# A change to a kernel

A Trainium2 kernel in raw Bass. Each change is traced through the code before it is run; then its result is given, and at the end why.

## The inputs

The reference program's inputs, by name, type and shape:

~~~text
x: float32 [2, 256, 128]
ctx_1024: float32 [2, 512, 128]
mask_BxS2_ff1: float32 [2, 512]
mask_SxS2_bk0: bool [256, 512]
mask_BxS2_ik1: int32 [2, 512]
L0_xattn_w_q: float32 [16, 128, 64]
L0_xattn_w_k: float32 [16, 128, 64]
L0_xattn_w_v: float32 [16, 128, 64]
L0_xattn_w_o: float32 [1024, 128]
L0_xattn_b_o: float32 [128]
L0_ffn_tile_sigs: float32 [8, 128]
L0_ffn_W: float32 [8, 128, 128]
L0_ffn_b: float32 [8, 128]
L1_xattn_Wq: float32 [128, 128]
L1_xattn_Wk: float32 [128, 128]
L1_xattn_Wv: float32 [128, 128]
L1_xattn_Wo: float32 [128, 128]
L1_ffn_Wq: float32 [128, 128]
L1_ffn_bq: float32 [128]
L1_ffn_Wk: float32 [128, 128]
L1_ffn_bk: float32 [128]
L1_ffn_Wv: float32 [128, 128]
L1_ffn_bv: float32 [128]
L1_ffn_Wo: float32 [128, 128]
L1_ffn_bo: float32 [128]
L1_ffn_ln1_g: float32 [128]
L1_ffn_ln1_b: float32 [128]
L1_ffn_ln2_g: float32 [128]
L1_ffn_ln2_b: float32 [128]
L1_ffn_gate_w: float32 [128, 8]
L1_ffn_gate_b: float32 [8]
L1_ffn_W1: float32 [8, 128, 512]
L1_ffn_b1: float32 [8, 512]
L1_ffn_W2: float32 [8, 512, 128]
L1_ffn_b2: float32 [8, 128]
L2_xattn_ln_gamma: float32 [128]
L2_xattn_ln_beta: float32 [128]
L2_xattn_w_q: float32 [128, 1024]
L2_xattn_w_kv: float32 [128, 2048]
L2_xattn_w_out: float32 [1024, 128]
L2_xattn_b_out: float32 [128]
L2_xattn_gate: float32 [1]
L2_ffn_weight: float32 [128, 128]
L2_ffn_bias: float32 [128]
L2_ffn_delta_w: float32 [128, 4]
L2_ffn_delta_act: float32 [1]
L3_xattn_Wq: float32 [128, 128]
L3_xattn_bq: float32 [128]
L3_xattn_Wk: float32 [128, 128]
L3_xattn_bk: float32 [128]
L3_xattn_Wv: float32 [128, 128]
L3_xattn_bv: float32 [128]
L3_ffn_attention_mask: float32 [4, 1, 512, 512]
L3_ffn_position_ids: int32 [4, 512]
L3_ffn_router_w: float32 [128, 1]
L3_ffn_router_b: float32 [1]
L3_ffn_wq: float32 [128, 128]
L3_ffn_wk: float32 [128, 128]
L3_ffn_wv: float32 [128, 128]
L3_ffn_wo: float32 [128, 128]
L3_ffn_w1: float32 [128, 512]
L3_ffn_w2: float32 [512, 128]
L3_ffn_ln1: float32 [128]
L3_ffn_ln2: float32 [128]
~~~

## The kernel

This version passes the check below. Parts that the changes do not touch are left out, as marked.

~~~python
from contextlib import ExitStack
import concourse.bass as bass
from concourse import mybir
F32 = mybir.dt.float32
F16 = mybir.dt.float16
BF16 = mybir.dt.bfloat16
I32 = mybir.dt.int32
U8 = mybir.dt.uint8
ALU = mybir.AluOpType
ACT = mybir.ActivationFunctionType
AX = mybir.AxisListType
P = 128
B, S, D = 2, 256, 128
SK = 512
NT = B * S // P
NC = B * SK // P
TOK = B * S
CTX = B * SK
H = 16
DH = 64
DN = 8
INNER = H * DH
NPAIR = INNER // P
E = 8
F = 512
NF = F // P
QB = 32
NQ = D // QB
EPS = 1e-5
BIG = 3.0e38
LAYER_NORMS = ["L0x", "L0f", "L1x", "L1f", "L1fn", "L1gn", "L2a", "L2b", "L2fa", "L3x", "L3f"]
PARTS = ((0, 0), (1, 0), (0, 1))
SLOTS = 32
NSEL = int(0.125 * S) - 1
GS = B * SLOTS
NXW = D + 1 + DN
PI = 3.141592653589793
LN2 = 0.6931471805599453
HPI = 2
UPH = B * 2
UPI = HPI * UPH
AHEAD = 3
class Attention:
    def __init__(self, name, heads, keys, dv, project=False, mask=None, scale=1.0):
        self.name, self.heads, self.keys, self.dv = name, heads, keys, dv
        self.project = project
        self.mask, self.scale = mask, scale
        self.kt = keys // P
        self.shared = mask == "zero"
        self.units = heads * UPH
# ... lines 51 to 54 left out
L3X = Attention("L3x", 1, SK, D, mask="row")
def affine(i, j, per, div):
    return i * (per // div) + j // div
ROWS = [("L0_xattn_b_o", 1), ("L0_ffn_b", E), ("L1_ffn_bv", 1), ("L1_ffn_bo", 1),
# ... lines 59 to 61 left out
ROW_AT = {}
NROWS = 0
# ... lines 64 to 66 left out
COLS = ["L1_ffn_bq", "L1_ffn_bk", "L3_xattn_bq", "L3_xattn_bk", "L3_ffn_router_w"]
NV = E * NF + len(COLS)
SHORT = [("L1_ffn_gate_b", E), ("L3_ffn_router_b", 1), ("L2_ffn_delta_act", 1), ("L2_xattn_gate", 1)]
NSHORT = sum(n for _, n in SHORT)
EXPONENT = 0x7F800000
ROUND_HALF = 0.5 * 1.5 * 2.0 ** 23
def build(nc, A, out):
    with ExitStack() as ctx:
        def sb(name, shape, dt=F32):
            return ctx.enter_context(nc.sbuf_tensor(name, shape, dt))
        named = {}
        def sem(name):
            if name not in named:
                named[name] = ctx.enter_context(nc.semaphore(name.replace(".", "_")))
            return named[name]
        bank = {b: ctx.enter_context(nc.psum_tensor(f"ps{b}", [P, 512], F32))
                for b in ["S0", "S1", "S2", "S3", "T0", "T1", "O", "M"]}
        full = {b: sem(f"full_{b}") for b in bank}
        free = {b: sem(f"free_{b}") for b in bank}
        fills = {b: 0 for b in bank}
        at = {}
        def take(pe, name, b, times=1):
            at[name] = (b, fills[b])
            if fills[b]:
                pe.wait_ge(free[b], fills[b])
            fills[b] += times
            return bank[b]
        def filled(eng, name, n=0):
            b, k = at[name]
            eng.wait_ge(full[b], k + 1 + n)
            return bank[b]
        def emptied(eng, name, n=0):
            b, k = at[name]
            eng.wait_ge(free[b], k + 1 + n)
        def free_of(name):
            return free[at[name][0]]
        X = sb("X", [P, NT, D])
# ... lines 104 to 108 left out
        one = sb("one", [P, 1])
# ... lines 110 to 112 left out
        before = sb("before", [P, E, E])
# ... lines 114 to 117 left out
        V = sb("V", [P, NC, INNER])
        O = sb("Oall", [P, NT, INNER])
        row_b = V[:, 6, :]
        VNH = ctxTm[:].bitcast(F16)[:, 0:CTX].rearrange("p (k d) -> p k d", k=NC)
        VNL = ctxTm[:].bitcast(F16)[:, CTX:2 * CTX].rearrange("p (k d) -> p k d", k=NC)
        ctx_in = V[:, NC - 1, :].rearrange("p (c d) -> p c d", c=NC)
        OT = V[:, 0:4, :].rearrange("p a c -> p (a c)").rearrange("p (c t) -> p c t", c=NPAIR)
# ... lines 125 to 133 left out
        PT = [sb(f"PT{k}", [P, SK]) for k in range(4)]
        PTH = [PT[k][:].bitcast(F16)[:, 0:SK] for k in range(4)]
        PTL = [PT[k][:].bitcast(F16)[:, SK:2 * SK] for k in range(4)]
        VH = V[:, 0:4, :].rearrange("p a c -> p (a c)").bitcast(F16).rearrange("p (k c) -> p k c", k=NC)
        VL = V[:, 4:8, :].rearrange("p a c -> p (a c)").bitcast(F16).rearrange("p (k c) -> p k c", k=NC)
# ... lines 139 to 150 left out
        Z = sb("Z", [P, 2 * UPH])
# ... lines 152 to 156 left out
        XN = [sb(f"XN{k}", [P, NT, D]) for k in range(2)]
        XT = [sb(f"XT{k}", [P, TOK]) for k in range(2)]
# ... lines 159 to 200 left out
        G = sb("G", [P, NT, 2, GS])
# ... lines 202 to 229 left out
        KW = maskf.bitcast(F16)
        zero_m = [Zt[:].bitcast(BF16)[:, k * SK:(k + 1) * SK] for k in range(2)]
        P32 = [t[:].rearrange("p t d -> p (t d)") for t in (acc, y_sb)]
        KN = kT1[:].bitcast(F16)
        q16 = qT1[:].bitcast(F16)
        route_w = Amat[:, 0:E, :]
        OTN = PT[0][:]
# ... lines 237 to 251 left out
        def values_of(a):
            return (VH, VL) if a.project else (VNH, VNL)
        def wide(t):
            return t.unsqueeze(1).broadcast_to([P, NT, D])
        def heads(g):
            h = 8 * (g // 2) + g % 2
            return slice(h, h + 7, 2)
        highs, high_count = {}, {}
        block = ctx.enter_context(nc.Block())
        def pe_ln(pe, name, src):
            ps = take(pe, f"{name}.xt", "M")
            for t in range(NT):
                pe.wait_ge(sem(f"{name}.xn"), t + 1)
                mm = pe.transpose(ps[:, t * P:(t + 1) * P], src[:, t, :], ident[:])
            mm.then_inc(full["M"], 1)
# ... lines 267 to 286 left out
        def pe_wide_values(pe, L, parts, banks="S0 S1 S2 S3"):
            names = banks.split()
            if L == "L0":
                pe.wait_ge(sem("ld.L0v"), 16)
            else:
                pe.wait_ge(sem("ld.L2"), 2 * 16)
            for n in parts:
                b = names[n % len(names)]
                ps = take(pe, f"{L}.V{n}", b)
                c, half = n // 2, n % 2
                pe.matmul(ps[:], ctxT[:, c * P:(c + 1) * P], bigw[:, 2, half * 512:(half + 1) * 512],
                          start=True, stop=True).then_inc(full[b], 1)
        def pe_attention(pe, a, KT, xT, last_v):
# ... lines 300 to 311 left out
            def reuse(name, k):
                b, base = at[name]
                if not isinstance(k, int) or base + k > 0:
                    pe.wait_ge(free[b], base + k)
            def proj(h, hh):
                pe.wait_ge(sem(f"{n}.ast"), h + 1)
                reuse(f"{n}.proj", h)
                pe.matmul(bank["M"][:], Ast[hh % 2][:], xT[:], start=True, stop=True).then_inc(full["M"], 1)
            def scores(i, j):
                u4 = i * (UPI // 4) + j // 4
                hh, b, q = j // 4, (j // 2) % 2, j % 2
                if j % 4 == 0:
                    if a.project:
                        emptied(pe, f"{n}.proj", i * HPI + hh)
                    else:
                        pe.wait_ge(sem(f"{n}.qst"), i * HPI + hh + 1)
                reuse(f"{n}.S{j % 4}", u4)
                for k, (qpart, kpart) in enumerate(PARTS):
# ... lines 330 to 334 left out
            def turn(i, j):
                if a.mask:
                    pe.wait_ge(sem(f"{n}.exp"), i * UPI + j + 1)
                else:
                    emptied(pe, f"{n}.S{j % 4}", affine(i, j, UPI, 4))
                reuse(f"{n}.T{j % 2}", affine(i, j, UPI, 2))
                for k in range(a.kt):
                    mm = pe.transpose(bank[f"T{j % 2}"][:, k * P:(k + 1) * P], Pb[j % 4][:, k * P:(k + 1) * P],
                                      ident[:])
                mm.then_inc(full[f"T{j % 2}"], 1)
            def values(i, j):
                if a.shared and j % 2:
                    pe.wait_ge(sem(f"{n}.split"), affine(i, j, UPI, 2) + 1)
                else:
                    emptied(pe, f"{n}.T{j % 2}", affine(i, j, UPI, 2))
                hh, b = j // 4, (j // 2) % 2
                if j % UPH == 0:
                    reuse(f"{n}.O", i * HPI + hh)
                col = (i * HPI + hh) * a.dv
                for k in range(a.kt):
                    for m, (ppart, vpart) in enumerate(PARTS):
                        mm = pe.matmul(bank["O"][:, (j % UPH) * a.dv:(j % UPH + 1) * a.dv],
                                       (PTH, PTL)[ppart][j % 4][:, k * P:(k + 1) * P],
                                       values_of(a)[vpart][:, b * a.kt + k, bass.ds(col, a.dv)],
                                       start=(k == 0 and m == 0), stop=(k == a.kt - 1 and m == 2))
                if j % UPH == UPH - 1:
                    mm.then_inc(full["O"], 1)
            def rounds(i, first, last):
                for j in range(min(UPI, a.units)):
                    if not (last and j + AHEAD >= min(UPI, a.units)):
                        scores(*shift(i, j + AHEAD))
                    turn(i, j)
                    if not (first and j < 2):
                        values(*shift(i, j - 2))
                    if a.project and j % 4 == 1 and not last:
                        proj(i * HPI + j // 4 + 2, j // 4)
# ... lines 371 to 380 left out
            for j in (2, 1):
                values(*((nr - 1, UPI - j) if nr else (0, a.units - j)))
        def shift(i, j):
            return (i + j // UPI, j % UPI) if j >= UPI or j < 0 else (i, j)
        def run(eng, a, rounds):
            nr = a.units // UPI
            if nr <= 1:
                rounds(0, True, True)
                return
            rounds(0, True, False)
            with eng.Fori(1, nr - 1) as i:
                rounds(i, False, False)
            rounds(nr - 1, False, True)
# ... lines 394 to 428 left out
        def pe_tiles(pe, name, b, lhs, rhs, n):
            ps = take(pe, name, b)
            for t in range(NT):
                mm = pe.matmul(ps[:, t * n:(t + 1) * n], lhs(t), rhs(t), start=True, stop=True)
            mm.then_inc(full[b], 1)
        def pe_one(pe, name, b, lhs, rhs, parts=P):
            ps = take(pe, name, b)
            pe.matmul(ps[0:parts, 0:rhs.shape[-1]], lhs, rhs, start=True, stop=True).then_inc(full[b], 1)
        def pe_onehot_turn(pe, name):
            ps = take(pe, f"{name}.cT", "M")
            pe.wait_ge(sem(f"{name}.factors"), 1)
            for t in range(NT):
                mm = pe.transpose(ps[0:E, t * P:(t + 1) * P], oh8[:, t, :], ident[:])
            mm.then_inc(full["M"], 1)
        def pe_onehot_rows(pe, name, rows8):
            emptied(pe, f"{name}.cT")
            pe_tiles(pe, f"{name}.b", "O", lambda t: ohT[:, t * P:(t + 1) * P], lambda t: rows8[:], D)
        def pe_l1x_kv(pe):
            pe.wait_ge(sem("ld.L1x"), 4 * 16)
            ps = take(pe, "L1x.wT", "T0")
            for k in range(4):
                mm = pe.transpose(ps[:, k * P:(k + 1) * P], sq[:, k, :], ident[:])
            mm.then_inc(full["T0"], 1)
            emptied(pe, "L1x.wT")
            pe_context_kv(pe, "L1x", sqT[:, 1, :], sqT[:, 2, :])
# ... lines 454 to 475 left out
        def pe_l1x(pe):
            pe.wait_ge(sem("L3f.posf"), 1)
            ps = take(pe, "L3f.pos", "O")
            pe.transpose(ps[:, 0:NT], pos_f[:], ident[0:NT, 0:NT]).then_inc(full["O"], 1)
            pe_wide_values(pe, "L2", range(0, 2), "T0 T1")
            pe_ln(pe, "L1x", XN[0])
            emptied(pe, "L1x.xt")
            pe_one(pe, "L1x.q", "M", sqT[:, 0, :], XT[0][:])
            pe_attention(pe, L1X, KN, XT[0], ["L1x.v0", "L1x.v1"])
            pe_out(pe, L1X, lambda c: sqT[:, 3, :], 1)
            pe_wide_values(pe, "L2", range(2, 6))
        def pe_context_kv(pe, name, wk, wv):
            for g in range(2):
                pe_one(pe, f"{name}.k{g}", f"S{g}", wk, ctxT[:, g * 512:(g + 1) * 512])
            for g in range(2):
                ps = take(pe, f"{name}.v{g}", f"S{2 + g}")
                for k in range(4):
                    c = 4 * g + k
                    mm = pe.matmul(ps[:, k * P:(k + 1) * P], ctxT[:, c * P:(c + 1) * P], wv, start=True, stop=True)
                mm.then_inc(full[f"S{2 + g}"], 1)
        def pe_l1f(pe):
# ... lines 497 to 515 left out
            def hidden(i, k2):
                par = k2 % 2
                pe.wait_ge(sem("moe.w1"), 2 * i + k2 + 1)
                for k in range(NF):
                    b, base = at[f"moe.h{k}"]
                    pe.wait_ge(free[b], base + 2 * i + k2)
                    for m, (wpart, xpart) in enumerate(PARTS):
                        mm = pe.matmul(bank[b][:], W1h[par][:, wpart, k * P:(k + 1) * P], X16[:, xpart, :],
                                       start=(m == 0), stop=(m == 2))
                    mm.then_inc(full[b], 1)
            def outputs(i, k2):
                b, base = at[f"moe.y{k2}"]
                pe.wait_ge(sem("moe.w2"), 2 * i + k2 + 1)
                pe.wait_ge(free[b], base + i)
                pe.wait_ge(sem("moe.hlow"), NF * (2 * i + k2 + 1))
                for t in range(NT):
                    for k in range(NF):
                        for m, (hpart, wpart) in enumerate(PARTS):
                            mm = pe.matmul(bank[b][:, t * P:(t + 1) * P], HT16[k2][:, hpart, k, t * P:(t + 1) * P],
                                           W2h[k2][:, wpart, k * D:(k + 1) * D],
                                           start=(k == 0 and m == 0), stop=(k == NF - 1 and m == 2))
                mm.then_inc(full[b], 1)
            def rounds(i, last):
                for k2 in range(2):
                    if not (last and k2 == 1):
                        hidden(i, k2 + 1)
                    outputs(i, k2)
# ... lines 543 to 553 left out
        def pe_l2x(pe):
            pe_wide_values(pe, "L2", range(8, 12))
            pe_wide_prep(pe, "L2", ("T0", "T1"), ("T0", "T1"))
            pe_wide_values(pe, "L2", range(12, 2 * NC))
            pe_ln(pe, "L2x", XN[1])
            emptied(pe, "L2x.xt")
            pe_attention(pe, L2X, KW, XT[1], [f"L2.V{v}" for v in range(2 * NC)])
            pe.wait_ge(sem("ld.L2wo"), 16)
            pe_out(pe, L2X, lambda c: bigw[:, 3, c * P:(c + 1) * P], NPAIR)
        def pe_l2f(pe):
            pe.wait_ge(sem("ld.L3x"), 3 * 16)
            pe_context_kv(pe, "L3x", sq[:, 11, :], sq[:, 12, :])
            ps = take(pe, "L2f.wT", "T0")
            pe.wait_ge(sem("L2f.wq"), 1)
            pe.transpose(ps[:, 0:P], sq[:, 9, :], ident[:]).then_inc(full["T0"], 1)
            pe_ln(pe, "L2f", y_sb)
            emptied(pe, "L2f.wT")
            emptied(pe, "L2f.xt")
            pe_tiles(pe, "L2f.y", "M", lambda t: XT[0][:, t * P:(t + 1) * P], lambda t: sqT[:, 4, :], D)
        def pe_l3x(pe):
            pe_ln(pe, "L3x", XN[1])
            emptied(pe, "L3x.xt")
            pe_one(pe, "L3x.q", "M", sq[:, 10, :], XT[1][:])
            pe_attention(pe, L3X, KN, XT[1], ["L3x.v0", "L3x.v1"])
        def pe_l3f(pe):
            def turned(name, src, b="O", parts=GS):
                ps = take(pe, name, b)
                pe.transpose(ps[:, 0:parts], src, ident[0:parts, 0:parts]).then_inc(full[b], 1)
# ... lines 582 to 627 left out
            mm.then_inc(full["S0"], 1)
            pe.wait_ge(sem("L3f.exp"), 1)
            for g in range(2):
                ps = take(pe, f"L3f.pt{g}", f"S{2 + g}")
# ... lines 632 to 662 left out
        def _(pe):
# ... lines 664 to 686 left out
            pe_l3f(pe)
        def act_copy(act, name, dst, n=512):
            ps = filled(act, name)
            nc.scalar.copy(dst, ps[:, 0:n]).then_inc(free_of(name), 1)
        def act_high(act, name, dst, bias=None, scale=1.0):
            ps = filled(act, name)
            src = ps[:] if len(dst.shape) == 2 else ps[:].rearrange("p (k d) -> p k d", d=dst.shape[-1])
            if bias is None:
                ins = nc.scalar.mul(dst, src, scale)
            else:
                ins = nc.scalar.activation(dst, src, ACT.Identity, bias=bias)
            ins.then_inc(sem(f"high_{at[name][0]}"), 1)
            highs[name] = high_count[at[name][0]] = high_count.get(at[name][0], 0) + 1
        def act_wide_prep(act, L):
            for g in range(4):
                dst = wqT if g // 2 == 0 else wkT
                act_copy(act, f"{L}.wT{g}", dst[:, (g % 2) * 4:(g % 2) * 4 + 4, :].rearrange("p c d -> p (c d)"))
            for g in range(4):
                ps = filled(act, f"{L}.A{g}")
                nc.scalar.copy(Amat[:, heads(g), :], ps[:].rearrange("p (c d) -> p c d", c=4))\
                    .then_inc(free_of(f"{L}.A{g}"), 1)
        def act_wide_values(act, L, parts):
            for n in parts:
                act_high(act, f"{L}.V{n}", VH[:, n // 2, (n % 2) * 512:(n % 2 + 1) * 512])
        def act_attention(act, a, last_mask=None):
            n = a.name
            def evac(i, j):
                ps = filled(act, f"{n}.T{j % 2}", affine(i, j, UPI, 2))
                if a.shared and j % 2:
                    if not isinstance(i, int) or i * UPI + j >= 4:
                        act.wait_ge(sem(f"{n}.split"), affine(i, j, UPI, 2) - 1)
                    nc.scalar.copy(P32[j // 2 % 2], ps[:]).then_inc(free[f"T{j % 2}"], 1)
                    return
                nc.scalar.copy(PTH[j % 4][:, 0:a.keys], ps[:, 0:a.keys]).then_inc(sem(f"{n}.high"), 1)
            def exps(i, j):
                if a.mask == "full":
                    emptied(act, f"{n}.S{j % 4}", affine(i, j, UPI, 4))
                else:
                    act.wait_ge(sem(f"{n}.max"), i * UPI + j + 1)
                if not isinstance(i, int) or i * UPI + j >= 4:
                    b, base = at[f"{n}.T{j % 2}"]
                    act.wait_ge(full[b], base + affine(i, j - 4, UPI, 2) + 1)
                if j % UPH == 0 and (not isinstance(i, int) or i * HPI + j // UPH >= 2):
                    emptied(act, f"{n}.O", i * HPI + j // UPH - 2)
                src = Sm[j % 4] if a.mask else bank[f"S{j % 4}"]
                nc.scalar.activation(Pb[j % 4][:, 0:a.keys], src[:, 0:a.keys], ACT.Exp, bias=nm[:, j % 4:j % 4 + 1],
                                     scale=-1.0 if a.mask == "full" else 1.0,
                                     accum_out=Z[:, j % (2 * UPH):j % (2 * UPH) + 1])\
                    .then_inc(sem(f"{n}.exp") if a.mask else free[f"S{j % 4}"], 1)
            def proj(h, hh):
                filled(act, f"{n}.proj", h)
                if not isinstance(h, int) or h >= 2:
                    b, base = at[f"{n}.S3"]
                    act.wait_ge(full[b], base + h - 1)
                nc.scalar.mul(Qst[hh % 2][:, 0:TOK], bank["M"][:], a.scale).then_inc(sem(f"{n}.qhigh"), 1)
            def rounds(i, first, last):
                for j in range(min(UPI, a.units)):
                    if not (last and j + 1 >= min(UPI, a.units)):
                        exps(*shift(i, j + 1))
                    evac(i, j)
                    if a.project and j % 4 == 2 and not last:
                        proj(i * HPI + j // 4 + 2, j // 4)
            if a.project:
                proj(0, 0)
                proj(1, 1)
            exps(0, 0)
            run(act, a, rounds)
        def act_out(act, a, chunks):
            for c in range(0, chunks, 2):
                act_copy(act, f"{a.name}.oT{c}", OT[:, c, :] if chunks > 1 else OTN)
        def act_context_kv(act, name, bias=None):
            for g in range(2):
                act_high(act, f"{name}.k{g}", KN[:, g * 512:(g + 1) * 512], bias)
            if name == "L1x":
                for g in range(2):
                    act_high(act, f"{name}.v{g}", VNH[:, 4 * g:4 * g + 4, :])
        def act_moe(act):
            act.wait_ge(sem("moe.centred"), 1)
            nc.scalar.activation(pr8[:], sc8[:], ACT.Exp).then_inc(sem("moe.exp"), 1)
            def gelus(i, k2):
                e = 2 * i + k2
                for k in range(NF + 1):
# ... lines 769 to 774 left out
                    if k:
                        if k == 1 and not (isinstance(i, int) and i == 0):
                            filled(act, f"moe.y{k2}", i - 1)
                        emptied(act, f"moe.h{k - 1}", e)
                        nc.scalar.copy(HT16[k2][:, 0, k - 1, :], Pb[k - 1][:]).then_inc(sem("moe.hhigh"), 1)
            gelus(0, 0)
            gelus(0, 1)
            with act.Fori(1, E // 2) as i:
                gelus(i, 0)
                gelus(i, 1)
        @block.scalar
        def _(act):
            act_copy(act, "ctxT0", ctxT[:, 0:512])
            act_copy(act, "L0x.xt", XT[0][:])
            act_wide_prep(act, "L0")
            act_wide_values(act, "L0", range(2 * NC))
            act_attention(act, L0X)
            act_out(act, L0X, NPAIR)
            act_copy(act, "L1x.wT", sqT[:, 0:4, :].rearrange("p k d -> p (k d)"))
            act_context_kv(act, "L1x")
            act.wait_ge(sem("ld.L0f"), 3 * 16)
            nc.scalar.sign(signs[:, 1, :], signs[:, 0, :]).then_inc(sem("L0f.sign"), 1)
            act_copy(act, "L0f.xt", XT[1][:])
            act.wait_ge(sem("ld.short"), 16 * len(SHORT))
            nc.scalar.activation(tanh_g[:], shortp["L2_xattn_gate"], ACT.Tanh).then_inc(sem("L2x.tanh"), 1)
            act.wait_ge(sem("L2f.delta"), 1)
            nc.scalar.activation(dexp[:], dlt[:], ACT.Tanh, scale=4.0).then_inc(sem("L2f.tanh"), 1)
            act.wait_ge(sem("L2f.tanh"), 1)
            nc.scalar.activation(dlt[:], dexp[:], ACT.Exp, scale=0.5 * LN2).then_inc(sem("L2f.dexp"), 1)
            act_wide_values(act, "L2", range(0, 2))
            act_copy(act, "L1x.xt", XT[0][:])
# ... lines 806 to 830 left out
            nc.scalar.activation(p3.rearrange("p k j -> p (k j)"), s3.rearrange("p k j -> p (k j)"),
                                 ACT.Exp).then_inc(sem("L3f.exp"), 1)
            ps = filled(act, "L3f.h")
            nc.scalar.activation(h3[:].rearrange("p k s -> p (k s)"), ps[:, 0:NF * GS], ACT.Gelu_apprx_tanh)\
                .then_inc(free_of("L3f.h"), 1)
        @block.vector
        def _(dve):
            chain, told = [0], [0]
            def link(ins):
                chain[0] += 1
                ins.then_inc(sem("dve_chain"), 1)
                dve.wait_ge(sem("dve_chain"), chain[0])
            def tell(semaphore):
                told[0] = (told[0] + 1) % 16
                dve.tensor_copy(small[:, told[0]:told[0] + 1], small[:, 62:63]).then_inc(semaphore, 1)
            def ln(name, src, dst, meanwhile=()):
# ... lines 847 to 856 left out
                for t in range(NT):
                    dve.tensor_scalar(dst[:, t, :], src[:, t, :], ln_mv[:, t, 0:1], ln_rs[:, t:t + 1],
                                      ALU.subtract, ALU.mult).then_inc(sem(f"{name}.xn"), 1)
            def copy(name, dst, n=512):
                ps = filled(dve, name)
                dve.tensor_copy(dst, ps[:, 0:n]).then_inc(free_of(name), 1)
            def low(name, dst, high, bias=None, scale=None):
                ps = filled(dve, name)
                dve.wait_ge(sem(f"high_{at[name][0]}"), highs[name])
# ... lines 866 to 874 left out
                ins.then_inc(free_of(name), 1)
            def halves(high, rest, src):
                link(dve.tensor_copy(high, src))
                return dve.tensor_tensor(rest, src, high, ALU.subtract)
            def wide_low(L, n):
                cols_ = slice((n % 2) * 512, (n % 2 + 1) * 512)
                low(f"{L}.V{n}", VL[:, n // 2, cols_], VH[:, n // 2, cols_])
            def lows(L, parts):
                return [lambda n=n: wide_low(L, n) for n in parts]
            def mask_prep():
                dve.wait_ge(sem("ld.mask_in"), 16)
                for q in range(2):
                    ins = dve.tensor_copy(P32[q], mask_in[:, q, :])
                link(ins)
                for q in range(2):
                    dve.tensor_reduce(any_key[:, q:q + 1], P32[q], AX.X, ALU.max)
                    ins = dve.tensor_scalar(mask_n[:, q, :], P32[q], 0.0, -1.0e9, ALU.is_equal, ALU.mult)
                link(ins)
                dve.wait_ge(sem("pconst"), 5)
                dve.tensor_scalar(heads_one[:], heads_of[:], 0.0, None, ALU.is_gt).then_inc(sem("heads"), 1)
            def attention(a, bias=None):
                n = a.name
                def stat(i, j):
                    ps = filled(dve, f"{n}.S{j % 4}", affine(i, j, UPI, 4))
                    if a.mask and (not isinstance(i, int) or i * UPI + j >= 4):
                        dve.wait_ge(sem(f"{n}.exp"), i * UPI + j - 3)
                    mxc, nmc = mx[:, j % 4:j % 4 + 1], nm[:, j % 4:j % 4 + 1]
                    k = f"{n}.stat"
                    if a.mask is None:
                        dve.tensor_reduce(nmc, ps[:, 0:a.keys], AX.X, ALU.max, negate=True)\
                            .then_inc(sem(f"{n}.max"), 1)
                        return
                    if a.mask == "zero":
                        dve.wait_ge(sem(f"{n}.zeros"), i * UPI + j + 1)
                        add = zero_m[j % 2]
                    else:
                        add = bias(j)
                    dve.memset(small[:, 56 + j % 4:57 + j % 4], 0.0)
                    if a.mask == "full":
                        dve.tensor_tensor_reduce(Sm[j % 4][:, 0:a.keys], ps[:, 0:a.keys], add, -1.0, BIG, ALU.add,
                                                 ALU.min, nmc).then_inc(free[f"S{j % 4}"], 1)
                        return
                    dve.tensor_tensor_reduce(Sm[j % 4][:, 0:a.keys], ps[:, 0:a.keys], add, 1.0, -BIG, ALU.add,
                                             ALU.max, mxc).then_inc(free[f"S{j % 4}"], 1)
                    if a.mask != "zero":
                        negate(i, j)
                def zeros(i, j):
                    ps = filled(dve, f"{n}.S{j % 4}", affine(i, j, UPI, 4))
                    dve.tensor_scalar(zero_m[j % 2], ps[:], 0.0, -BIG, ALU.is_equal, ALU.mult)\
                        .then_inc(sem(f"{n}.zeros"), 1)
                def negate(i, j):
                    mxc, nmc = mx[:, j % 4:j % 4 + 1], nm[:, j % 4:j % 4 + 1]
                    emptied(dve, f"{n}.S{j % 4}", affine(i, j, UPI, 4))
                    dve.tensor_scalar(nmc, mxc, -2.0, 0.5, ALU.mult, ALU.mult).then_inc(sem(f"{n}.max"), 1)
                def evac(i, j):
                    ps = bank[f"T{j % 2}"]
                    dve.wait_ge(sem(f"{n}.high"), (affine(i, j, UPI, 2) if a.shared else i * UPI + j) + 1)
                    dve.tensor_tensor(PTL[j % 4][:, 0:a.keys], ps[:, 0:a.keys], PTH[j % 4][:, 0:a.keys],
                                      ALU.subtract).then_inc(free[f"T{j % 2}"], 1)
                def proj(h, hh):
                    dve.wait_ge(sem(f"{n}.qhigh"), h + 1)
                    dve.scalar_tensor_tensor(out=Qst[hh % 2][:, TOK:2 * TOK], in0=bank["M"][:], scalar=a.scale,
                                             in1=Qst[hh % 2][:, 0:TOK], op0=ALU.mult, op1=ALU.subtract)\
                        .then_inc(free["M"], 1)
                def recip(i, hh):
                    k = hh % 2
                    dve.reciprocal(rZ[:, k, :], Z[:, k * UPH:(k + 1) * UPH]).then_inc(sem(f"{n}.rz"), 1)
                    if a.mask == "full":
                        dve.wait_ge(sem(f"{n}.rz"), 2 * (i * HPI + hh) + 1)
                        dve.tensor_tensor(rZ[:, k, :].rearrange("p (b q) -> p b q", b=B),
                                          rZ[:, k, :].rearrange("p (b q) -> p b q", b=B),
                                          any_key[:].unsqueeze(1).broadcast_to([P, B, 2]), ALU.mult)\
                            .then_inc(sem(f"{n}.rz"), 1)
                def norm(i, hh):
                    ps = filled(dve, f"{n}.O", i * HPI + hh)
                    each = 2 if a.mask == "full" else 1
                    dve.wait_ge(sem(f"{n}.rz"), each * (i * HPI + hh + 1))
                    col = (i * HPI + hh) * a.dv
                    dve.tensor_tensor(O[:, :, bass.ds(col, a.dv)],
                                      ps[:, 0:UPH * a.dv].rearrange("p (t v) -> p t v", t=UPH),
                                      rZ[:, hh % 2, :].unsqueeze(2).broadcast_to([P, UPH, a.dv]), ALU.mult)\
                        .then_inc(free["O"], 1)
                def rounds(i, first, last):
                    for j in range(min(UPI, a.units)):
                        if a.project and j % 4 == 3 and not last:
                            proj(i * HPI + j // 4 + 2, j // 4)
                        end = min(UPI, a.units) if last else j + 4
                        if j + 2 < end:
                            stat(*shift(i, j + 2))
                        if a.mask == "zero":
                            if j + 3 < end:
                                zeros(*shift(i, j + 3))
                            if j + 2 < end:
                                negate(*shift(i, j + 2))
                        head = (i, j // 4 - 1) if j >= 4 else (i - 1, HPI - 1)
                        if j % 4 == 0 and not (first and j == 0):
                            recip(*head)
                        if j % 4 == 1 and not (first and j == 1):
                            norm(*head)
                        if not (a.shared and j % 2):
                            evac(i, j)
                if a.project:
                    proj(0, 0)
                    proj(1, 1)
                if a.mask == "zero":
                    zeros(0, 0)
                    for j in range(2):
                        zeros(0, j + 1)
                        stat(0, j)
                        negate(0, j)
                else:
                    stat(0, 0)
                    stat(0, 1)
                run(dve, a, rounds)
                nr = a.units // UPI
                head = (nr - 1, HPI - 1) if nr else (0, 0)
                recip(*head)
                norm(*head)
            def out_copies(a, chunks, between=()):
                for k, c in enumerate(range(1, chunks, 2)):
                    copy(f"{a.name}.oT{c}", OT[:, c, :])
                    for step in between[k:k + 1]:
                        step()
            def add_out(name, bias=None):
                if bias is not None:
                    link(dve.tensor_tensor(X[:], X[:], wide(bias), ALU.add))
                ps = filled(dve, name)
                dve.tensor_tensor(X[:], X[:], ps[:].rearrange("p (t d) -> p t d", t=NT), ALU.add)\
                    .then_inc(free_of(name), 1)
                emptied(dve, name)
            def choose(src, count):
                dve.wait_ge(sem("consts2"), 1)
                e_ = src[:].unsqueeze(3).broadcast_to([P, NT, E, E])
                j_ = src[:].unsqueeze(2).broadcast_to([P, NT, E, E])
                dve.tensor_tensor(g88, j_, e_, ALU.is_gt)
                link(dve.tensor_tensor(h88, j_, e_, ALU.is_equal))
                link(dve.tensor_tensor(h88, h88, before[:].unsqueeze(1).broadcast_to([P, NT, E, E]), ALU.mult))
                link(dve.tensor_tensor(g88, g88, h88, ALU.add))
                link(dve.tensor_reduce(rk8[:], g88, AX.X, ALU.add))
                link(dve.tensor_scalar(oh8[:], rk8[:], count - 0.5, None, ALU.is_lt))
            def l1x_low(g, k):
                if k == "k":
                    low(f"L1x.k{g}", KN[:, CTX + g * 512:CTX + (g + 1) * 512], KN[:, g * 512:(g + 1) * 512])
                else:
                    low(f"L1x.v{g}", VNL[:, 4 * g:4 * g + 4, :], VNH[:, 4 * g:4 * g + 4, :])
# ... lines 1020 to 1063 left out
            def copy_rows(name):
                ps = filled(dve, name)
                dve.tensor_copy(ohT[:], ps[0:E, :]).then_inc(free_of(name), 1)
            def l1x():
                ln("L1x", X, XN[0], lows("L2", range(0, 1)))
                wide_low("L2", 1)
                l3_angles()
                low("L1x.q", q16[:, TOK:2 * TOK], q16[:, 0:TOK], scale=float(DN) ** -0.5)
                tell(sem("L1x.keys"))
                attention(L1X, lambda j: mask_n[:, j % 2, :])
                add_out("L1x.y")
            def hidden_low(i, k2):
                for k in range(NF):
                    dve.wait_ge(sem("moe.hhigh"), NF * (2 * i + k2) + k + 1)
                    dve.tensor_tensor(HT16[k2][:, 1, k, :], Pb[k][:], HT16[k2][:, 0, k, :], ALU.subtract)\
                        .then_inc(sem("moe.hlow"), 1)
            def split_W1(i, k2):
                dve.wait_ge(sem(f"ld.W1_{k2}"), 16 * (i + 1))
                dve.tensor_copy(W1h[k2][:, 0, :], W1[k2][:]).then_inc(sem("moe.w1high"), 1)
                dve.wait_ge(sem("moe.w1high"), 2 * i + k2 + 1)
                dve.tensor_tensor(W1h[k2][:, 1, :], W1[k2][:], W1h[k2][:, 0, :], ALU.subtract)\
                    .then_inc(sem("moe.w1"), 1)
            def l1f():
# ... lines 1087 to 1122 left out
                dve.tensor_tensor(sc8[:], sc8[:], rank[:].unsqueeze(2).broadcast_to([P, NT, E]), ALU.subtract)\
                    .then_inc(sem("moe.centred"), 1)
                dve.wait_ge(sem("moe.exp"), 1)
                hidden_low(0, 0)
                split_W1(1, 0)
# ... lines 1128 to 1136 left out
                def add_up(i, k2):
                    ps = filled(dve, f"moe.y{k2}", i)
                    if k2:
                        emptied(dve, "moe.y0", i)
                    elif not (isinstance(i, int) and i == 0):
                        emptied(dve, "moe.y1", i - 1)
                    for t in range(NT):
                        ins = dve.scalar_tensor_tensor(out=acc[:, t, :], in0=ps[:, t * P:(t + 1) * P],
                                                       scalar=oh8[:, t, bass.ds(2 * i + k2, 1)], in1=acc[:, t, :],
                                                       op0=ALU.mult, op1=ALU.add)
                    ins.then_inc(free_of(f"moe.y{k2}"), 1)
                def rounds(i, first, last):
                    for k2 in range(2):
                        e = 2 * i + k2
                        if not (first and k2 == 0):
                            hidden_low(i, k2)
                        if not last and not (first and k2 == 0):
                            split_W1(i + 1, k2)
                        if k2:
                            add_up(i, 0)
                        elif not first:
                            add_up(i - 1, 1)
# ... lines 1159 to 1182 left out
                def some(first, last):
                    for step in weights[first:last]:
                        link(step())
# ... lines 1186 to 1198 left out
            def l3x_k(g):
                low(f"L3x.k{g}", KN[:, CTX + g * 512:CTX + (g + 1) * 512], KN[:, g * 512:(g + 1) * 512],
                    bias=colp["L3_xattn_bk"])
            def l3x_v(g):
                ps = filled(dve, f"L3x.v{g}")
                part = XN[1] if g else tmp
                link(dve.tensor_tensor(part[:], ps[:].rearrange("p (k d) -> p k d", k=4),
                                       wide(rowp["L3_xattn_bv"]), ALU.add))
                halves(VNH[:, 4 * g:4 * g + 4, :], VNL[:, 4 * g:4 * g + 4, :], part[:])\
                    .then_inc(free_of(f"L3x.v{g}"), 1)
# ... lines 1209 to 1267 left out
            def rms(src, gain, k):
                link(dve.tensor_tensor(hn[:], src, src, ALU.mult))
                link(dve.tensor_reduce(ss[:, 0:1], hn[:], AX.X, ALU.add))
                dve.tensor_scalar(ss[:, 1:2], ss[:, 0:1], 1.0 / D, 1e-6, ALU.mult, ALU.add)\
                    .then_inc(sem("L3f.ms"), 1)
                dve.wait_ge(sem("L3f.rms"), k)
                dve.scalar_tensor_tensor(out=hn[:], in0=src, scalar=ss[:, 2:3], in1=rowp[gain][0:GS, :],
                                         op0=ALU.mult, op1=ALU.mult).then_inc(sem("L3f.hn"), 1)
            def l3_constants():
                dve.memset(pick[:], 0.0)
                dve.memset(par[:], 0.0)
                link(dve.memset(block_m[:], -1.0e30))
                for r in range(2):
                    dve.memset(par[r * GS:(r + 1) * GS, r:r + 1], 1.0)
                    for b in range(B):
                        p0 = r * GS + b * SLOTS
                        ins = dve.memset(block_m[p0:p0 + SLOTS, b * SLOTS:b * SLOTS + NSEL], 0.0)
                for k in range(4):
                    ins = dve.memset(inv[:, k:k + 1], 10000.0 ** (-k / 4.0))
                link(ins)
            def l3_positions():
                dve.tensor_copy(rw_all[:], colp["L3_ffn_router_w"].broadcast_to([P, P])).then_inc(sem("L3f.rw"), 1)
                dve.tensor_tensor(twice[:], ident[:, 0:GS], ident[:, GS:2 * GS], ALU.add).then_inc(sem("L3f.twice"), 1)
# ... lines 1291 to 1308 left out
            def l3f():
# ... lines 1310 to 1381 left out
                dve.tensor_tensor(s3, s3, mx3[:].unsqueeze(2).broadcast_to(pairs), ALU.subtract)\
                    .then_inc(sem("L3f.s3"), 1)
                dve.wait_ge(sem("L3f.exp"), 1)
                link(dve.tensor_reduce(mx3[:], p3, AX.X, ALU.add))
                link(dve.reciprocal(mx3[:], mx3[:]))
# ... lines 1387 to 1417 left out
            dve.wait_ge(sem("ld.x"), 16)
            ln("L0x", X, XN[0])
            copy("ctxT1", ctxT[:, 512:1024])
            emptied(dve, "ctxT0")
            emptied(dve, "ctxT1")
            dve.wait_ge(sem("ld.mask"), 16)
            link(dve.tensor_tensor(ctxTm[:], ctxT[:], maskf, ALU.mult))
            halves(KW[:, 0:CTX], KW[:, CTX:2 * CTX], ctxTm[:]).then_inc(sem("L0x.keys"), 1)
            mask_prep()
            for n in range(2 * NC):
                wide_low("L0", n)
            attention(L0X)
            out_copies(L0X, NPAIR)
            dve.wait_ge(sem("ld.rows"), 16 * len(ROWS))
            link(dve.tensor_tensor(X[:], X[:], wide(rowp["L0_xattn_b_o"]), ALU.add))
            for t in range(NT):
                ps = filled(dve, f"L0x.y{t}")
                dve.tensor_tensor(X[:, t, :], X[:, t, :], ps[:, 0:P], ALU.add).then_inc(free_of(f"L0x.y{t}"), 1)
            for t in range(NT):
                emptied(dve, f"L0x.y{t}")
# ... lines 1438 to 1446 left out
        def _(pool):
            def rstd(name):
                pool.wait_ge(sem("ln.var"), LAYER_NORMS.index(name) + 1)
                pool.tensor_tensor(ln_rs[:], ln_ve[:], minus_half[:], ALU.pow).then_inc(sem("ln.rstd"), 1)
            def stage_A(a, L):
                n = a.name
                for g in range(4):
                    emptied(pool, f"{L}.A{g}")
                for h in range(2):
                    pool.tensor_copy(Ast[h][:], Amat[:, h, :]).then_inc(sem(f"{n}.ast"), 1)
                def stage(i, k):
                    filled(pool, f"{n}.proj", i * HPI + k)
                    pool.tensor_copy(Ast[k][:], Amat[:, bass.ds(i * HPI + k + 2, 1), :].rearrange("p a d -> p (a d)"))\
                        .then_inc(sem(f"{n}.ast"), 1)
                def split(i, j):
                    u2 = affine(i, j, UPI, 2)
                    emptied(pool, f"{n}.T1", u2)
                    pool.tensor_tensor(PTH[j % 4], P32[j // 2 % 2], one[:].broadcast_to([P, SK]), ALU.mult)\
                        .then_inc(sem(f"{n}.shigh"), 1)
                    pool.wait_ge(sem(f"{n}.shigh"), u2 + 1)
                    pool.tensor_tensor(PTL[j % 4], P32[j // 2 % 2], PTH[j % 4], ALU.subtract)\
                        .then_inc(sem(f"{n}.split"), 1)
                def rounds(i, first, last):
                    for j in range(1, UPI, 2):
                        if j % 4 == 1 and not last:
                            stage(i, j // 4)
                        if a.shared:
                            split(i, j)
                run(pool, a, rounds)
            def stage_heads(a, q):
                n = a.name
                emptied(pool, q)
                pool.wait_ge(sem("heads"), 1)
                def stage(h, k):
                    pool.tensor_tensor(Qst[k][:], q16, heads_one[:, bass.ds(h, 1)].broadcast_to([P, 2 * TOK]), ALU.mult)\
                        .then_inc(sem(f"{n}.qst"), 1)
                for h in range(2):
                    stage(h, h)
                with pool.Fori(1, a.heads // 2) as i:
                    for k in range(2):
                        filled(pool, f"{n}.S3", 2 * i + k - 2)
                        stage(2 * i + k, k)
# ... lines 1489 to 1512 left out
            pool.wait_ge(sem("consts"), 5)
            pool.memset(one[:], 1.0).then_inc(sem("consts"), 1)
            pool.memset(s_half[:], -0.5).then_inc(sem("pconst"), 1)
            pool.wait_ge(sem("pconst"), 5)
# ... lines 1517 to 1524 left out
            def split_W2(i, k2, first):
                pool.wait_ge(sem(f"ld.W2_{k2}"), 16 * (i + 1))
                if not first:
                    filled(pool, f"moe.y{k2}", i - 1)
                src = W2[k2][:].rearrange("p k d -> p (k d)")
                pool.tensor_tensor(W2h[k2][:, 0, :], src, one[:].broadcast_to([P, NF * D]), ALU.mult)\
                    .then_inc(sem("moe.w2high"), 1)
                pool.wait_ge(sem("moe.w2high"), 2 * i + k2 + 1)
                pool.tensor_tensor(W2h[k2][:, 1, :], src, W2h[k2][:, 0, :], ALU.subtract)\
                    .then_inc(sem("moe.w2"), 1)
# ... lines 1535 to 1543 left out
            pool.wait_ge(sem("L1g.added"), 3)
            pool.tensor_tensor(KW[:, CTX:2 * CTX], ctxT[:], KW[:, 0:CTX], ALU.subtract).then_inc(sem("L2x.keys"), 1)
            with pool.Fori(1, E // 2) as i:
                for k2 in range(2):
# ... lines 1548 to 1559 left out
        def _(sp):
# ... lines 1561 to 1563 left out
            for k, w in enumerate(("q", "k", "v")):
                sp.dma_start(bigw[:, k, :].rearrange("p (h c) -> p h c", h=H),
                             A[f"L0_xattn_w_{w}"].rearrange("h d c -> d h c"))\
                    .then_inc(sem("ld.L0v" if w == "v" else "ld.L0"), 16)
            sp.dma_start(maskf, A["mask_BxS2_ff1"].rearrange("b s -> (b s)").partition_broadcast(P))\
                .then_inc(sem("ld.mask"), 16)
            sp.dma_start(mask_in[:], A["mask_SxS2_bk0"].rearrange("(q p) s -> p q s", p=P)).then_inc(sem("ld.mask_in"), 16)
            sp.dma_start(bigw[:, 3, :].rearrange("p (c d) -> p c d", c=NPAIR),
# ... lines 1572 to 1608 left out
            def expert_W1(e, k2):
                sp.dma_start(W1[k2][:], A["L1_ffn_W1"][bass.ds(e, 1), :, :].rearrange("a d f -> d (a f)"))\
                    .then_inc(sem(f"ld.W1_{k2}"), 16)
            def expert_W2(e, k2):
                sp.dma_start(W2[k2][:], A["L1_ffn_W2"][bass.ds(e, 1), :, :].rearrange("a (k p) d -> p (a k) d", p=P))\
                    .then_inc(sem(f"ld.W2_{k2}"), 16)
# ... lines 1615 to 1637 left out
NAMES = ["x", "ctx_1024", "mask_BxS2_ff1", "mask_SxS2_bk0", "mask_BxS2_ik1",
# ... lines 1639 to 1645 left out
def kernel(**inputs):
# ... lines 1647 to 1652 left out
    for name in NAMES:
        a = _np.ascontiguousarray(inputs[name])
        arrays[f"in_{name}"] = a
        aps[name] = nc.dram_tensor(f"in_{name}", a.shape, _mybir.dt.from_np(a.dtype), kind="ExternalInput").ap()
    out = nc.dram_tensor("out_0", (B, S, D), F32, kind="ExternalOutput").ap()
# ... lines 1658 to 1661 left out
~~~

## The check

Each version is built for the chip and then run in the instruction-level simulator with its race detector on. The run must end, and the outputs must be finite and agree with the reference within bounds. A version can fail by a data race, a semaphore race, a deadlock, NaN or inf, wrong values, a read of memory that it has not written, or a refusal by the build. The simulator fills memory that was never written with NaN and refuses most reads of bytes that still belong to an earlier tile.

## Change 1, to the kernel above

~~~diff
--- before.py
+++ after.py
@@ -343,15 +343,16 @@
                                       ident[:])
                 mm.then_inc(full[f"T{j % 2}"], 1)
             def values(i, j):
-                if a.shared and j % 2:
-                    pe.wait_ge(sem(f"{n}.split"), affine(i, j, UPI, 2) + 1)
-                else:
-                    emptied(pe, f"{n}.T{j % 2}", affine(i, j, UPI, 2))
+                emptied(pe, f"{n}.T{j % 2}", affine(i, j, UPI, 2))
                 hh, b = j // 4, (j // 2) % 2
                 if j % UPH == 0:
                     reuse(f"{n}.O", i * HPI + hh)
                 col = (i * HPI + hh) * a.dv
-                for k in range(a.kt):
+                for k in range(a.kt if a.shared else 0):
+                    mm = pe.matmul(bank["O"][:, (j % UPH) * a.dv:(j % UPH + 1) * a.dv],
+                                   PT[j % 4][:, k * P:(k + 1) * P], V[:, b * a.kt + k, bass.ds(col, a.dv)],
+                                   start=(k == 0), stop=(k == a.kt - 1))
+                for k in range(0 if a.shared else a.kt):
                     for m, (ppart, vpart) in enumerate(PARTS):
                         mm = pe.matmul(bank["O"][:, (j % UPH) * a.dv:(j % UPH + 1) * a.dv],
                                        (PTH, PTL)[ppart][j % 4][:, k * P:(k + 1) * P],
@@ -712,14 +713,12 @@
             n = a.name
             def evac(i, j):
                 ps = filled(act, f"{n}.T{j % 2}", affine(i, j, UPI, 2))
-                if a.shared and j % 2:
-                    if not isinstance(i, int) or i * UPI + j >= 4:
-                        act.wait_ge(sem(f"{n}.split"), affine(i, j, UPI, 2) - 1)
-                    nc.scalar.copy(P32[j // 2 % 2], ps[:]).then_inc(free[f"T{j % 2}"], 1)
+                if a.shared:
+                    nc.scalar.copy(PT[j % 4][:], ps[:]).then_inc(free[f"T{j % 2}"], 1)
                     return
                 nc.scalar.copy(PTH[j % 4][:, 0:a.keys], ps[:, 0:a.keys]).then_inc(sem(f"{n}.high"), 1)
             def exps(i, j):
-                if a.mask == "full":
+                if a.mask in ("full", "zero"):
                     emptied(act, f"{n}.S{j % 4}", affine(i, j, UPI, 4))
                 else:
                     act.wait_ge(sem(f"{n}.max"), i * UPI + j + 1)
@@ -730,7 +729,7 @@
                     emptied(act, f"{n}.O", i * HPI + j // UPH - 2)
                 src = Sm[j % 4] if a.mask else bank[f"S{j % 4}"]
                 nc.scalar.activation(Pb[j % 4][:, 0:a.keys], src[:, 0:a.keys], ACT.Exp, bias=nm[:, j % 4:j % 4 + 1],
-                                     scale=-1.0 if a.mask == "full" else 1.0,
+                                     scale=-1.0 if a.mask in ("full", "zero") else 1.0,
                                      accum_out=Z[:, j % (2 * UPH):j % (2 * UPH) + 1])\
                     .then_inc(sem(f"{n}.exp") if a.mask else free[f"S{j % 4}"], 1)
             def proj(h, hh):
@@ -787,7 +786,8 @@
             act_copy(act, "ctxT0", ctxT[:, 0:512])
             act_copy(act, "L0x.xt", XT[0][:])
             act_wide_prep(act, "L0")
-            act_wide_values(act, "L0", range(2 * NC))
+            for v in range(2 * NC):
+                act_copy(act, f"L0.V{v}", V[:, v // 2, (v % 2) * 512:(v % 2 + 1) * 512])
             act_attention(act, L0X)
             act_out(act, L0X, NPAIR)
             act_copy(act, "L1x.wT", sqT[:, 0:4, :].rearrange("p k d -> p (k d)"))
@@ -910,16 +910,17 @@
                     else:
                         add = bias(j)
                     dve.memset(small[:, 56 + j % 4:57 + j % 4], 0.0)
-                    if a.mask == "full":
+                    if a.mask in ("full", "zero"):
                         dve.tensor_tensor_reduce(Sm[j % 4][:, 0:a.keys], ps[:, 0:a.keys], add, -1.0, BIG, ALU.add,
                                                  ALU.min, nmc).then_inc(free[f"S{j % 4}"], 1)
                         return
                     dve.tensor_tensor_reduce(Sm[j % 4][:, 0:a.keys], ps[:, 0:a.keys], add, 1.0, -BIG, ALU.add,
                                              ALU.max, mxc).then_inc(free[f"S{j % 4}"], 1)
-                    if a.mask != "zero":
-                        negate(i, j)
+                    negate(i, j)
                 def zeros(i, j):
                     ps = filled(dve, f"{n}.S{j % 4}", affine(i, j, UPI, 4))
+                    if not isinstance(i, int) or i * UPI + j >= 2:
+                        emptied(dve, f"{n}.S{(j - 2) % 4}", affine(i, j - 2, UPI, 4))
                     dve.tensor_scalar(zero_m[j % 2], ps[:], 0.0, -BIG, ALU.is_equal, ALU.mult)\
                         .then_inc(sem(f"{n}.zeros"), 1)
                 def negate(i, j):
@@ -928,7 +929,7 @@
                     dve.tensor_scalar(nmc, mxc, -2.0, 0.5, ALU.mult, ALU.mult).then_inc(sem(f"{n}.max"), 1)
                 def evac(i, j):
                     ps = bank[f"T{j % 2}"]
-                    dve.wait_ge(sem(f"{n}.high"), (affine(i, j, UPI, 2) if a.shared else i * UPI + j) + 1)
+                    dve.wait_ge(sem(f"{n}.high"), i * UPI + j + 1)
                     dve.tensor_tensor(PTL[j % 4][:, 0:a.keys], ps[:, 0:a.keys], PTH[j % 4][:, 0:a.keys],
                                       ALU.subtract).then_inc(free[f"T{j % 2}"], 1)
                 def proj(h, hh):
@@ -964,14 +965,12 @@
                         if a.mask == "zero":
                             if j + 3 < end:
                                 zeros(*shift(i, j + 3))
-                            if j + 2 < end:
-                                negate(*shift(i, j + 2))
                         head = (i, j // 4 - 1) if j >= 4 else (i - 1, HPI - 1)
                         if j % 4 == 0 and not (first and j == 0):
                             recip(*head)
                         if j % 4 == 1 and not (first and j == 1):
                             norm(*head)
-                        if not (a.shared and j % 2):
+                        if not a.shared:
                             evac(i, j)
                 if a.project:
                     proj(0, 0)
@@ -981,7 +980,6 @@
                     for j in range(2):
                         zeros(0, j + 1)
                         stat(0, j)
-                        negate(0, j)
                 else:
                     stat(0, 0)
                     stat(0, 1)
@@ -1424,8 +1422,6 @@
             link(dve.tensor_tensor(ctxTm[:], ctxT[:], maskf, ALU.mult))
             halves(KW[:, 0:CTX], KW[:, CTX:2 * CTX], ctxTm[:]).then_inc(sem("L0x.keys"), 1)
             mask_prep()
-            for n in range(2 * NC):
-                wide_low("L0", n)
             attention(L0X)
             out_copies(L0X, NPAIR)
             dve.wait_ge(sem("ld.rows"), 16 * len(ROWS))
@@ -1458,20 +1454,10 @@
                     filled(pool, f"{n}.proj", i * HPI + k)
                     pool.tensor_copy(Ast[k][:], Amat[:, bass.ds(i * HPI + k + 2, 1), :].rearrange("p a d -> p (a d)"))\
                         .then_inc(sem(f"{n}.ast"), 1)
-                def split(i, j):
-                    u2 = affine(i, j, UPI, 2)
-                    emptied(pool, f"{n}.T1", u2)
-                    pool.tensor_tensor(PTH[j % 4], P32[j // 2 % 2], one[:].broadcast_to([P, SK]), ALU.mult)\
-                        .then_inc(sem(f"{n}.shigh"), 1)
-                    pool.wait_ge(sem(f"{n}.shigh"), u2 + 1)
-                    pool.tensor_tensor(PTL[j % 4], P32[j // 2 % 2], PTH[j % 4], ALU.subtract)\
-                        .then_inc(sem(f"{n}.split"), 1)
                 def rounds(i, first, last):
                     for j in range(1, UPI, 2):
                         if j % 4 == 1 and not last:
                             stage(i, j // 4)
-                        if a.shared:
-                            split(i, j)
                 run(pool, a, rounds)
             def stage_heads(a, q):
                 n = a.name
~~~

### Trace

1. Hunks in order.
 - PE `values`: every unit waits `free[T]`. The shared layer does four fp32 matmuls from `PT[j % 4]` and `V` into bank O.
 - ACT `evac`: shared units copy T0/T1 into whole `PT[j % 4]` and increment `free[T]`. The `split` wait and `P32` go.
 - ACT `exps`: "zero" waits `free[S]` instead of `L0x.max`, with scale -1.
 - ACT L0 values: `act_copy` into fp32 `V`, incrementing `free`, replaces `act_high`.
 - DVE `stat`: "zero" takes the -1/BIG/min form into `nm`. `zeros` gains a wait on `free[S{(j-2)%4}]`. `negate` calls go.
 - DVE `evac`: its count is simplified, and shared layers no longer call it.
 - DVE `wide_low("L0", n)` and Pool `split` are removed.

2. L0 sizes: `UPH` = 4, `UPI` = 8, 64 units, so `nr` = 8. Rounds are 0, a loop over 1..6, and 7. The layer has `project`, mask "zero" and `shared`, as the removed branches and `attention(L0X)` imply. Its constructor line is left out.

3. New matmul operands. `PT[j % 4][:, k*P:(k+1)*P]` is [128,128] fp32. `V[:, b*4+k, ds(col,64)]` is [128,64] fp32, with chunks 0..7 and columns up to 15*64+64 = 1024, inside `V`. The output goes to columns (j%4)*64 of bank O, and each unit's group opens and closes before the next opens. The PSUM page of the Trainium skill says a starting matmul clears written-bits of the bank, not data, so finished columns survive. This is legal.

4. Who writes `V` before it is read? ACT's 16 copies put chunk v//2, half v%2 exactly where `values` reads. Each waits `full` and increments `free` once, the increment DVE's `low` used to give. `highs` is counted per `act_high` call, so dropping 16 producers and their 16 waits keeps later totals in step. `V[:, 7]` is also `ctx_in`. Its copy follows `full` of `L0.V14`, whose matmul depends on the transposed context and follows it on PE. The opening PE lines are left out, but DVE wrote the same bytes behind the same fill before.

5. `PT` reuse: can `evac(u)` overwrite what `values(u-4)` reads? PE's loop is `scores(j+3)`, `turn(j)`, `values(j-2)`, so `turn(4)` follows `values(0)` and even `values(1)`. The TensorE page says matmuls complete in program order, so `full[T]` of turn(u) covers values(u-4). In the other direction, values(u) waits T's free count u//2+1, counted within this layer: unit 0 needs 1, unit 27 needs 14, unit 63 needs 32. ACT increments once per unit, so these match.

6. Mask arithmetic. `Sm` = -(s + add), `nm` = min of it = -max, and the exponent is -Sm + nm = s + add - max. A masked key gives about -3e38, finite, and exp is 0. The values agree with the old form. `nm` and `Sm` come from the same instruction that increments `free[S]`, so `exps` sees both. `stat(u)` still waits `exp` >= u-3, covering exp(u-4), the last reader of `Sm[u%4]` and `nm`.

7. `zero_m` has two slots. Without `negate`, is stat(u-2) finished before zeros(u)? For u=2 the wait is S0, count 1, again counted within this layer. For u=8 it is j=0, affine(1,-2,8,4) = 2-1 = 1, S2, count 2: unit 6. For u=63 it is S1 index 15: unit 61. In the prologue `stat(0,0)` is issued before `zeros(0,2)`, and in the rounds stat(j+2) precedes zeros(j+3), so the wait can always be met. The slot is protected, without deadlock.

8. Removed waits and what else rested on them. DVE `recip(i, hh)` reads `Z[:, k * UPH:(k + 1) * UPH]` with no wait of its own. ACT writes those columns as `accum_out` of `exps`. What tells DVE that the four sums are there? Formerly DVE `evac(2)` waited `L0x.high`, incremented by ACT's `evac(2)`, which comes after `exps(3)` on ACT. That wait is gone for the shared layer.

9. First `recip`, at round 0, j=4: it reads Z 0..3. Immediately before it, `stat(0,6)` waits `exp` >= 3, which covers only units 0..2. Then `zeros(0,7)` waits `full[S3]` of scores(7). PE issues scores(7) at its j=4, after `turn(3)` waited `exp` >= 4. Unit 3 is therefore ordered through PE. DVE `proj` at j=3 also waits `qhigh`, which ACT raises after exps(3). Ordered.

10. Middle trip, round i, j=0: `recip(i-1, 1)` reads Z 4..7. `zeros(i,3)` waits scores(i,3), issued by PE after turn(i-1,7), which waited for all of the previous round's exps. Ordered too.

11. Last round, i=7: `end` is 8. At j=4, `zeros(7,7)` is the last zeros, and `recip(7,0)` is covered as in step 9. At j=5, `stat(7,7)` waits `exp` >= 60 and `norm(7,0)` waits bank O of head 14. That fill ends with values(59), issued at PE j=5 after turn(61), so exps through unit 61 are known. At j=6 and j=7 there is no stat, no zeros, no proj and, now, no evac: DVE issues nothing.

12. After `run`, `recip(7, 1)` runs at once and reads Z 4..7, the sums of units 60..63. Nothing orders exps 62 and 63 before it. The old version had DVE `evac` at j=6, whose `high` wait came after exps(7,7). Does a later line help? `norm(7,1)` waits for bank O, but only after `recip` has read. Does ACT wait for DVE? The DVE work for units 62 and 63 ends at `stat`, and exp 63 comes after it, so ACT never holds for this `recip`. `attention` and `run` are fully printed, so no hidden wait sits between.

13. Other effects: `recip` would probably take the sums left by head 13 in columns 6 and 7, giving wrong values as well. The race is the more direct finding, since the detector sees an ACT write and a DVE read of the same `Z` columns unordered. Pool's remaining `rounds` only stages `Ast` and keeps its counts.

14. Weighing: operands, counts, mask arithmetic and slot reuse all close. The one open place is the final `recip` of L0x against the `accum_out` writes of units 62 and 63, unordered on every schedule. It should be met before any output comparison. The forecast is a data race on `Z`.

Verdict before the run: it fails with a data race (chance of passing: 5 in 100).

### Result

The version failed with a data race.

~~~text
RaceCondition: Single-core race (core 0)
READ(Z) without proper synchronization with prior op WRITE(Z) which is Activation instruction #166, but this READ is only synchronized with Activation instructions through #164.
Prior Instruction I-4290 : ACT Activation wait:S[full_T0]>=31 out=[dt.float32@Pb2_set:[[512, 128], [1, 512]], dt.float32@Z_set+6:[[8, 128], [1, 1]]] in=[dt.float32@scores_m_set+1024:[[2048, 128], [1, 512]], dt.float32@nm_set+2:[[4, 128], [1, 1]], -1, 0] func=ActivationFunctionType.Exp  update:S[L0x_exp]++1
Current Instruction I-5495 : DVE Reciprocal out=[dt.float32@rZ_set+4:[[8, 128], [1, 4]]] in=[dt.float32@Z_set+4:[[8, 128], [1, 4]]]  update:S[L0x_rz]++1
~~~

## Trying a fix

Step 12 found it: `READ(Z)` is I-5495, the final `recip(7, 1)` reading columns 4 to 7. `WRITE(Z)` is I-4290, Activation #166, whose `Z_set+6` is unit 62. A wait on `L0x.exp` in `recip` replaces the dropped ordering and covers every head.

~~~diff
--- before.py
+++ after.py
@@ -940,4 +940,6 @@
                 def recip(i, hh):
                     k = hh % 2
+                    if a.shared:
+                        dve.wait_ge(sem(f"{n}.exp"), UPH * (i * HPI + hh + 1))
                     dve.reciprocal(rZ[:, k, :], Z[:, k * UPH:(k + 1) * UPH]).then_inc(sem(f"{n}.rz"), 1)
                     if a.mask == "full":
~~~

The last `recip` waits for `L0x.exp` at 4 * (7 * 2 + 1 + 1) = 64, so the sums of units 60 to 63 are written. All `stat` calls precede it, and exp 63 needs no later DVE work, so no deadlock follows. Earlier heads wait for counts already implied. Later exp increments follow the counted ones on ACT. The main risk is a left-out line that relied on the removed Pool or DVE work. Chance of passing: 82 in 100.

The patched version passed the check.

The pass confirms that no other fault stops this version; it was not run on a chip. The patch cures the race: the final `recip` really waits for all four sums. For earlier heads the count adds no order. It gives up almost nothing, since `norm` after the final `recip` waits on bank O for those units anyway. The risk named from left-out lines was a guess, and the pass shows none. The printed code shows no further place to mend.

## Why change 1 failed

The rule comes from the overview page of the Trainium skill: engines run independently and are ordered only by semaphores. A read of another engine's `accum_out` therefore needs a wait that covers the write.

In the passing kernel DVE `evac` at j=6 of the last round gave that order. It waited for `L0x.high` >= 32, which ACT raises after exps(7,7). A chip could read stale sums without it (not run).

The trace in hindsight. The forecast was right. Step 12 decided it, with step 11 placing DVE's knowledge at unit 61. One detail of step 4 is false: DVE did not write the same bytes behind the same fill before. `VL` packs chunks 6 and 7 into `V[:, 7]`, so its first half was written behind `L0.V12` and `L0.V13`, and its second half behind `L0.V14` and `L0.V15`. ACT's copies now write the two halves behind V14 and V15, which are no earlier fills, so the slip does not touch the forecast. Step 2 inferred the left-out L0x constructor, and step 4 leaned on left-out opening PE lines. The patched version keeps the matmul operands, the mask form and the `zero_m` wait, and passes, which supports steps 3, 6 and 7 and the `PT` reuse of step 5 in the simulator. Step 13's stale sums from head 13 were not observed, since the detector stopped the run first.

To carry over. When a change removes an engine's evacuation step, list what else its wait ordered, here the `accum_out` sums, and trace the last round and the call after the loop, where the later units' waits no longer exist.
